# A change to a kernel

A Trainium2 kernel in Tile for eight cores. Each change is traced through the code before it is run; then its result is given, and at the end why.

## The inputs

From the reference program:

~~~python
kernel_name = 'mk_vit_tower_d1_tok_img1024_r4_2910c6'
~~~

The reference program's inputs, by name, type and shape, before any split over the cores:

~~~text
x: bfloat16 [32, 512, 256, 4]
L0_tok_weight: bfloat16 [256, 4]
L0_tok_weighted_sum: bfloat16 [256, 256]
L0_attn_Wq: bfloat16 [256, 256]
L0_attn_bq: bfloat16 [256]
L0_attn_Wk: bfloat16 [256, 256]
L0_attn_bk: bfloat16 [256]
L0_attn_Wv: bfloat16 [256, 256]
L0_attn_bv: bfloat16 [256]
L0_attn_Wo: bfloat16 [256, 256]
L0_attn_bo: bfloat16 [256]
L0_attn_Wpk: bfloat16 [256, 256]
L0_attn_bpk: bfloat16 [256]
L0_attn_Wpq: bfloat16 [256, 256]
L0_attn_bpq: bfloat16 [256]
L0_attn_rel_emb: bfloat16 [128, 256]
L0_attn_ln_g: bfloat16 [256]
L0_attn_ln_b: bfloat16 [256]
L0_ffn_router_w: bfloat16 [256, 8]
L0_ffn_router_b: bfloat16 [8]
L0_ffn_w1: bfloat16 [8, 256, 1024]
L0_ffn_b1: bfloat16 [8, 1024]
L0_ffn_w2: bfloat16 [8, 1024, 256]
L0_ffn_b2: bfloat16 [8, 256]
~~~

## The kernel

This version passes the check below. Parts that the changes do not touch are left out, as marked.

~~~python
import math
import numpy as np
import ml_dtypes
import concourse.bass as bass
from concourse.kernels.custom_comms import mesh
from concourse import mybir
F32 = mybir.dt.float32
BF = mybir.dt.bfloat16
U32 = mybir.dt.uint32
ALU = mybir.AluOpType
ACTF = mybir.ActivationFunctionType
AX = mybir.AxisListType
NPBF = ml_dtypes.bfloat16
GROUP = [list(range(8))]
def input_shard_spec():
    return {
        "x": (("core_a", "core_b", "hbm"), None, None, None),
        "L0_ffn_w1": (("core_a", "core_b", "hbm"), None, None),
        "L0_ffn_b1": (("core_a", "core_b", "hbm"), None),
        "L0_ffn_w2": (("core_a", "core_b", "hbm"), None, None),
        "L0_ffn_b2": (("core_a", "core_b", "hbm"), None),
    }
def _bucket(r):
    a = abs(r)
    if a <= 32:
        b = r
    else:
        b = (math.ceil(math.log(a / 32) / math.log(127 / 32) * 31 - 1e-5) + 32) * (1 if r > 0 else -1)
    return min(127, max(0, b + 64))
# ... lines 30 to 54 left out
def rstd(nc, t):
    nc.scalar.activation(out=t[:], in_=t[:], func=ACTF.Ln)
    nc.scalar.activation(out=t[:], in_=t[:], func=ACTF.Exp, scale=-0.5)
class K:
    pass
def load_consts(tc, k, pool, sp):
    nc = tc.nc
    cs = _consts()
    ident = cs.pop("ident")
    early = {n: cs.pop(n) for n in ("gx", "gy", "e2")}
    for group, where in (({"ident": ident}, pool), (early, sp), (cs, pool)):
        w = sum(v.shape[1] for v in group.values())
        t = where.tile([128, w], BF, name="c_" + next(iter(group)))
# ... lines 68 to 75 left out
    k.idf = pool.tile([128, 128], F32, name="c_idf")
    nc.gpsimd.tensor_copy(k.idf[:], k.ident)
def load_weights(tc, k, ins, pool):
    nc = tc.nc
    for n in ("Wq", "Wk", "Wv", "Wo", "Wpk", "Wpq"):
        t = pool.tile([128, 2, 256], BF, name="w_" + n)
        nc.gpsimd.dma_start(out=t[:], in_=ins["L0_attn_" + n][:, :].rearrange("(a p) f -> p a f", p=128))
        setattr(k, n, t)
def setup_tables(tc, k, ins, keep, sp):
    nc = tc.nc
    V = nc.vector
    if True:
        pp = k.pp
        rel = sp.tile([128, 256], BF, name="rel")
        nc.scalar.dma_start(out=rel[:], in_=ins["L0_attn_rel_emb"][:, :])
        bc = {}
        for n in ("ln_g", "ln_b", "bpk", "bpq"):
            t = sp.tile([128, 256], BF, name="bc_" + n)
            nc.scalar.dma_start(out=t[:], in_=ins["L0_attn_" + n][:].partition_broadcast(128))
            bc[n] = t
        st = sp.tile([128, 6], F32, name="st")
        mv = sp.tile([128, 2], F32, name="mv")
        V.bn_stats(out=st[:], in_=rel[:])
        V.bn_aggr(out=mv[:], in_=st[:])
        rs = sp.tile([128, 1], F32, name="rs")
        V.tensor_scalar(out=rs[:], in0=mv[:, 1:2], scalar1=1e-5, scalar2=None, op0=ALU.add)
        rstd(nc, rs)
        re0 = sp.tile([128, 256], F32, name="re0")
        V.tensor_scalar(out=re0[:], in0=rel[:], scalar1=mv[:, 0:1], scalar2=rs[:], op0=ALU.subtract, op1=ALU.mult)
        V.tensor_tensor(out=re0[:], in0=re0[:], in1=bc["ln_g"][:], op=ALU.mult)
        re = sp.tile([128, 256], BF, name="re")
# ... lines 107 to 110 left out
        pt = pp.tile([128, 4, 256], BF, name="pt", tag="sm")
        for a in range(2):
            nc.tensor.transpose(pt[:, 0, a * 128:(a + 1) * 128], re[:, a * 128:(a + 1) * 128], k.ident)
        reT = sp.tile([128, 256], BF, name="reT")
        V.tensor_copy(reT[:], pt[:, 0, :])
        P = {}
        for n in ("pk", "pq"):
            yield
            ps = pp.tile([128, 256], F32, name="ps_" + n, tag="sm")
            W = k.Wpk if n == "pk" else k.Wpq
            for a in range(2):
                nc.tensor.matmul(ps[:], reT[:, a * 128:(a + 1) * 128], W[:, a, :], start=(a == 0), stop=(a == 1))
            t = sp.tile([128, 256], BF, name="t_" + n)
            V.tensor_tensor(out=t[:], in0=ps[:], in1=bc["b" + n][:], op=ALU.add)
            P[n] = t
        k.tabX = nc.dram_tensor("tabX", [256, 512], BF)
        k.tabY = nc.dram_tensor("tabY", [16, 32, 512], BF)
        zr = sp.tile([128, 16, 136], BF, name="zr")
# ... lines 129 to 132 left out
        k.pds = [[nc.dram_tensor(f"pd{i}_{t}", [4, 128, 512], BF) for t in range(4)] for i in range(3)]
        dpk = sp.tile([128, 2], F32, name="dpk")
        for n, g, dram in (("pk", k.gx, k.tabX), ("pq", k.gy, k.tabY)):
            for a in range(2):
                yield
                yield
                ps = pp.tile([128, 512], F32, name="ps_tab", tag="sm")
                nc.tensor.matmul(ps[:], P[n][:, a * 128:(a + 1) * 128], g[:], start=True, stop=True)
                t = sp.tile([128, 512], BF, name="t_tab", bufs=2)
# ... lines 142 to 148 left out
        cols = sp.tile([128, 2, 3, 8], BF, name="cols")
        yield
        ps2 = pp.tile([128, 2, 2], F32, name="ps2", tag="sm")
        for a in range(2):
            nc.tensor.matmul(ps2[:, a, :], P["pq"][:, a * 128:(a + 1) * 128], k.e2, start=True, stop=True)
        pq2 = sp.tile([128, 2, 2], F32, name="pq2")
# ... lines 155 to 159 left out
        k.WqE = keep.tile([128, 2, 16, 32], BF, name="WqE")
        k.WkE = keep.tile([128, 2, 16, 32], BF, name="WkE")
# ... lines 162 to 164 left out
        for W, E, lo, hi in ((k.Wq, k.WqE, 0, 1), (k.Wk, k.WkE, 1, 3)):
# ... lines 166 to 168 left out
            wT = sp.tile([128, 2, 256], BF, name="wT" + nm)
            yield
            pt = pp.tile([128, 4, 256], BF, name="pt", tag="sm")
# ... lines 172 to 176 left out
            pe = pp.tile([128, 2, 16, 3], F32, name="pe", tag="sm")
# ... lines 178 to 184 left out
        bcol = sp.tile([128, 2, 2], BF, name="bcol")
# ... lines 186 to 188 left out
        pd = pp.tile([1, 3, 16, 4], F32, name="pd", tag="sm")
# ... lines 190 to 198 left out
        brow = sp.tile([128, 16, 4, 32], F32, name="brow")
        nc.scalar.dma_start(out=brow[0:96:32].rearrange("v h r d -> v (h r d)"), in_=bc0[:, :])
        brb = sp.tile([1, 2, 256], BF, name="brb")
# ... lines 202 to 209 left out
        bd = nc.dram_tensor("bext_rows", [48, 128], F32)
        nc.sync.dma_start(out=bd[:, :].rearrange("(v a) b -> v (a b)", v=3), in_=brow[0:96:32].rearrange("v h r d -> v (h r d)"))
        k.bext = keep.tile([128, 48], F32, name="bext")
        brt = sp.tile([48, 128], F32, name="brt")
# ... lines 214 to 218 left out
        pb = pp.tile([128, 48], F32, name="pb", tag="sm")
        nc.tensor.transpose(pb[:], brt[:], k.idf[0:48, 0:48])
        V.tensor_copy(k.bext[:], pb[:])
        k.rowm = keep.tile([128, 2], F32, name="rowm")
# ... lines 223 to 225 left out
        k.ksc = keep.tile([128, 2], F32, name="ksc")
# ... lines 227 to 231 left out
        k.WoP = keep.tile([128, 8, 256], BF, name="WoP")
        for b in range(4):
            nc.sync.dma_start(out=k.WoP[32 * b:32 * b + 32, :, :], in_=ins["L0_attn_Wo"][:, :].rearrange("(i r) o -> r i o", r=32))
        bvb = sp.tile([128, 2, 2], BF, name="bvb")
# ... lines 236 to 238 left out
        po = pp.tile([128, 2], F32, name="po", tag="sm")
# ... lines 240 to 242 left out
        k.bo2 = keep.tile([128, 2], F32, name="bo2")
# ... lines 244 to 247 left out
def put_values(nc, k, t, pv):
    src = pv[:].rearrange("p u (i o d) -> p u i o d", o=2, d=16)
    dst = k.Va[:, t:t + 2, :, :].rearrange("p u (i o) r -> p u i o r", o=2)
    for o in range(2):
        nc.scalar.copy(dst[:, :, :, o, 16 * o:16 * o + 16], src[:, :, :, o, :])
def tok_stage(tc, k, ins, sp, side):
    nc = tc.nc
    V = nc.vector
    T = nc.tensor
    pp = k.pp
    wd = sp.tile([128, 2, 4], F32, name="wd")
    V.tensor_copy(wd[:], k.wdb[:])
    wsT = sp.tile([128, 2, 256], BF, name="wsT")
# ... lines 261 to 263 left out
    def trans(c, n):
        if n == 0:
            xts[c] = sp.tile([128, 2, 4, 512], BF, name="xT", bufs=2)
        i, d = n // 4, n % 4
        if d % 2 == 0:
            pxs[c] = pp.tile([128, 1024], BF, name="px", bufs=2)
# ... lines 270 to 279 left out
    def mix(c, u):
        a, d = u // 4, u % 4
        cs = slice(c * 512, (c + 1) * 512)
        ph = pp.tile([128, 512], F32, name="ph", bufs=3)
        for i in range(2):
            T.matmul(ph[:], wsT[:, i, a * 128:(a + 1) * 128], xts[c][:, i, d, :], start=(i == 0), stop=(i == 1))
        if d == 0:
            nc.scalar.activation(out=k.hT[:, a, cs], in_=ph[:], func=ACTF.Copy, scale=wd[:, a, 0:1])
        else:
            V.scalar_tensor_tensor(out=k.hT[:, a, cs], in0=ph[:], scalar=wd[:, a, d:d + 1], in1=k.hT[:, a, cs], op0=ALU.mult, op1=ALU.add)
    def norm(c):
        cs = slice(c * 512, (c + 1) * 512)
        hb = sp.tile([128, 2, 512], BF, name="hb", bufs=2)
        sq = sp.tile([128, 2, 512], BF, name="sq", bufs=2)
        pm = pp.tile([128, 512], F32, name="pm")
        p2 = pp.tile([128, 512], F32, name="p2", tag="p2")
# ... lines 296 to 301 left out
        ms = sp.tile([128, 512], F32, name="ms", bufs=2)
        m2 = sp.tile([128, 512], F32, name="m2", bufs=2)
# ... lines 304 to 307 left out
        for a in range(2):
            xc = sp.tile([128, 512], F32, name="xc", bufs=2)
            nc.gpsimd.tensor_tensor(out=xc[:], in0=k.hT[:, a, cs], in1=ms[:], op=ALU.subtract)
            V.tensor_tensor(out=k.xh[:, a, cs], in0=xc[:], in1=m2[:], op=ALU.mult)
    def values(c, t):
        pv = pp.tile([128, 2, 256], F32, name="pv", tag="p2")
        for u in range(2):
            for a in range(2):
                o = c * 512 + (t + u) * 128
                T.matmul(pv[:, u, :], k.xh[:, a, o:o + 128], k.Wv[:, a, :], start=(a == 0), stop=(a == 1), skip_group_check=True)
        put_values(nc, k, c * 4 + t, pv)
    with tc.manual_schedule(engines={mybir.EngineType.PE}):
        pw = pp.tile([128, 1024], BF, name="px", bufs=2)
# ... lines 321 to 326 left out
        for c in range(4):
            for u in range(8):
                mix(c, u)
                if c < 3:
                    trans(c + 1, u)
                if c > 0 and u == 2:
                    norm(c - 1)
                if c > 1 and u < 2:
                    values(c - 2, 2 * u)
                next(side, None)
# ... lines 337 to 339 left out
def attention(tc, k, mode="plain", flag=None):
    nc = tc.nc
    V = nc.vector
    T = nc.tensor
# ... lines 344 to 346 left out
    with tc.sbuf_pool(name="atts", bufs=1) as sp, tc.psum_pool(name="attp", bufs=1) as pp:
        ALL = (0, 4)
        def project(W, h, bs, tag="prep"):
            p = pp.tile([128, 512], F32, name="prep", tag=tag)
            for a in range(2):
                for b in range(*bs):
                    T.matmul(p[32 * b:32 * b + 32, :], W[:, a, h, :], k.xh[:, a, b * 512:(b + 1) * 512], start=(a == 0), stop=(a == 1), skip_group_check=True)
            return p
        def prep_q(h, st, bs=ALL):
            pq = project(k.WqE, h, bs, "prep" if bs == ALL else "cx")
            if bs[0] == 0:
                st.qs = k.qs0 if h == 0 else sp.tile([128, 512], BF, name="qs", bufs=4)
# ... lines 359 to 368 left out
        def spread_q(h, st, bs):
            if bs[0] == 0:
                st.rep = sp.tile([128, 4, 512], BF, name="rep", bufs=2)
                st.Qd = sp.tile([128, 4, 512], BF, name="dgq", bufs=3)
            rep = st.rep
            n = bs[1] - bs[0]
            a0 = qd[h][:, :, :]
            nc.sync.dma_start(out=rep[:, bs[0]:bs[1], :].rearrange("p b t -> p (b t)"), in_=bass.AP(tensor=a0.tensor, offset=512 * bs[0], ap=[[0, 8], [2048, 16], [1, 512 * n]]))
            m = k.rmask
            mb = bass.AP(tensor=m.tensor, offset=m.offset, ap=[list(m.ap[0]), [0, 64], [1, 8]])
            for b in range(*bs):
                eng = V if h == 0 and b > 0 else nc.gpsimd
                eng.tensor_tensor(out=st.Qd[:, b, :].rearrange("p (g r) -> p g r", r=8), in0=rep[:, b, :].rearrange("p (g r) -> p g r", r=8), in1=mb, op=ALU.mult)
        def prep_k(h, st, bs=ALL):
            pk = project(k.WkE, h, bs)
            if bs[0] == 0:
                st.KR = k.KR0 if h == 0 else sp.tile([128, 512], BF, name="KR", bufs=4)
                st.KL = k.KL0 if h == 0 else sp.tile([128, 256], BF, name="KL", bufs=4)
                st.Y = sp.tile([128, 4, 4, 384], BF, name="Y", bufs=3)
            r = slice(32 * bs[0], 32 * bs[1])
            V.tensor_scalar(out=st.KR[r, :], in0=pk[r, :], scalar1=k.ksc[r, 0:1], scalar2=k.bext[r, 16 + h:17 + h], op0=ALU.mult, op1=ALU.add)
            if bs != ALL:
                nc.scalar.activation(out=st.KL[r, :], in_=pk[r, 256:512], func=ACTF.Identity, scale=k.ksc[r, 1:2], bias=k.bext[r, 32 + h:33 + h])
                return
            V.tensor_scalar(out=st.KL[r, :], in0=pk[r, 256:512], scalar1=k.ksc[r, 1:2], scalar2=k.bext[r, 32 + h:33 + h], op0=ALU.mult, op1=ALU.add)
        def tables(h):
            st = K()
            st.h = h
            st.TY = k.TY0 if h == 0 else sp.tile([128, 377], BF, name="TY", bufs=3)
            a0 = k.tabY[:, :, :]
            nc.sync.dma_start(out=st.TY[:], in_=bass.AP(tensor=a0.tensor, offset=h * 32 * 512, ap=[[0, 4], [512, 32], [1, 377]]))
            st.WX = k.WX0 if h == 0 else sp.tile([128, 504], BF, name="WX", bufs=3)
            a0 = k.tabX[:, :]
            nc.sync.dma_start(out=st.WX[:], in_=bass.AP(tensor=a0.tensor, offset=h * 16 * 512, ap=[[1, 8], [512, 16], [1, 504]]))
            return st
        def pmat(st, kt, b, out):
            T.matmul(out, st.KR[32 * b:32 * b + 32, kt * 128:(kt + 1) * 128], st.TY[32 * b:32 * b + 32, :], start=True, stop=True)
        def bank(i):
            return pp.tile([128, 4, 128], F32, name=f"ps{i}")[:].rearrange("p a b -> p (a b)")[:, 0:377]
        def pfast(st, bs):
            for kt in range(4):
                y = (k.ht, k.tl)[kt // 2][:].rearrange("p j b d -> p (j b d)")[:, 1508 * (kt % 2):1508 * (kt % 2) + 1508].rearrange("p (b v) -> p b v", b=4)
                tiles = [bank(b) for b in range(*bs) if kt % 2 == 0 or b not in (1, 2)]
                if kt % 2:
                    py = pp.tile([128, 2, 512], F32, name="py")
                    tiles[1:1] = [py[:, 0, 0:377], py[:, 1, 0:377]]
                for b in range(*bs):
                    pmat(st, kt, b, tiles[b])
                nc.scalar.copy(y[:, 0, :], tiles[0])
                if kt % 2:
                    V.tensor_copy(y[:, 1:3, :], py[:, :, 0:377])
                else:
                    V.tensor_copy(y[:, 1, :], tiles[1])
                    (nc.scalar.copy if bs != ALL else V.tensor_copy)(y[:, 2, :], tiles[2])
                if bs == ALL:
                    nc.scalar.copy(y[:, 3, :], tiles[3])
                pstore(st, kt, y, bs, False)
        def plast(st):
            y = sp.tile([128, 4, 377], BF, name="ysb", bufs=3)
            for kt in range(4):
                t = bank(kt)
                pmat(st, kt, 3, t)
                if kt % 2:
                    V.tensor_copy(y[:, kt, :], t)
                else:
                    nc.scalar.copy(y[:, kt, :], t)
                pstore(st, kt, y[:, kt:kt + 1, :], (3, 4), False)
        def pstage(st, kt, bp):
            if bp == 0:
                st.ysb = sp.tile([128, 4, 377], BF, name="ysb", bufs=3)
            py = pp.tile([128, 2, 512], F32, name="py")
            for i in range(2):
                b = 2 * bp + i
                T.matmul(py[:, i, 0:377], st.KR[32 * b:32 * b + 32, kt * 128:(kt + 1) * 128], st.TY[32 * b:32 * b + 32, :], start=True, stop=True)
            V.tensor_copy(st.ysb[:, 2 * bp:2 * bp + 2, :], py[:, :, 0:377])
            if bp == 1:
                pstore(st, kt, st.ysb, ALL, True)
        def pstore(st, kt, y, bs, reads):
            dram = k.pds[st.h % 3][kt]
            nc.sync.dma_start(out=dram[bs[0]:bs[1], :, 0:377].rearrange("b k v -> k b v"), in_=y[:, 0:bs[1] - bs[0], :])
            if reads:
                flush()
            j0, j1 = (128 if kt == 0 else 0), (256 if kt == 3 else 384)
            a0 = dram[:, :, :]
            k.later.append(lambda: nc.sync.dma_start(out=st.Y[:, kt, bs[0]:bs[1], j0:j1], in_=bass.AP(tensor=a0.tensor, offset=127 + j0 + 65536 * bs[0], ap=[[511, 128], [65536, bs[1] - bs[0]], [1, j1 - j0]])))
        def flush():
            todo, k.later = k.later, []
            for f in todo:
                f()
        groups = [
            (9, 0, [(0, 3), (1, 3), (3, 0), (3, 1)]),
            (1, 3, [(0, 1), (1, 2), (2, 3), (0, 2)]),
            (0, 4, [(0, 0), (1, 1), (2, 2), (3, 3)]),
            (-1, 3, [(1, 0), (2, 1), (3, 2), (2, 0)]),
        ]
        def qk(st, c, banks, late):
            for i in range(4):
                for b in range(4):
                    if ((b + c) % 4 == 0) != late:
                        continue
                    if i == 0:
                        banks[b] = pp.tile([128, 4, 128], F32, name=f"ps{b}")
                    kt, qt = groups[(b + c) % 4][2][i]
                    rows = slice(32 * b, 32 * b + 32)
                    lhsT = st.KL[rows, kt * 128 - 256:kt * 128 - 128] if qt < kt - 1 else st.KR[rows, kt * 128:(kt + 1) * 128]
                    T.matmul(banks[b][:, i, :], lhsT, st.qs[rows, qt * 128:(qt + 1) * 128], start=(i == 0), stop=True, skip_group_check=True)
        def bias(st, c, banks, mid):
            probs = [None] * 4
            kw = dict(start=False, stop=True, skip_group_check=True)
            for j in (1, 2, 0, 3):
                b = (j - c) % 4
                d, n, blocks = groups[j]
                if j == 0:
                    mid()
                ps = banks[b]
                if n:
                    kt0, qt0 = blocks[0]
                    for gl in range(16):
                        o = 8 * (16 * d + gl)
                        mv = st.Qd[:, b, :].rearrange("p (t q) -> p t q", q=128)[:, qt0:qt0 + n, 8 * gl:8 * gl + 8]
                        T.matmul(ps[:, 0:n, 8 * gl:8 * gl + 8], st.WX[:, 248 - o:376 - o], mv, **kw)
                    o = 128 * (d + 1)
                    T.matmul(ps[:, 0:n, :], k.ident, st.Y[:, kt0:kt0 + n, b, o:o + 128], **kw)
                if mode == "max":
                    for i, (kt, qt) in enumerate(blocks):
                        m = st.mx[:, b, qt * 128:(qt + 1) * 128]
                        V.tensor_tensor(out=m, in0=m, in1=ps[:, i, :], op=ALU.max)
                    continue
                pr = sp.tile([128, 4, 128], BF, name="pr", bufs=10)
                nc.scalar.activation(out=pr[:], in_=ps[:], func=ACTF.Exp, scale=scale)
                probs[b] = pr
            return probs
        def row_max(st):
            mc = sp.tile([128, 16], F32, name="mc", bufs=2)
            for b in range(4):
                mt = pp.tile([128, 4, 128], F32, name="cx")
                for qt in range(4):
                    T.transpose(mt[:, qt, :], st.mx[:, b, qt * 128:(qt + 1) * 128], k.idf[:])
                V.tensor_reduce(out=mc[:, 4 * b:4 * b + 4], in_=mt[:], axis=AX.X, op=ALU.max)
            mh = sp.tile([128, 2, 16], BF, name="mh", bufs=2)
            V.tensor_scalar(out=mc[:], in0=mc[:], scalar1=-1.0, scalar2=None, op0=ALU.mult)
            V.tensor_copy(mh[:, 0, :], mc[:])
            V.tensor_tensor(out=mh[:, 1, :], in0=mc[:], in1=mh[:, 0, :], op=ALU.subtract)
            mp = pp.tile([32, 128], BF, name="prep")
            T.transpose(mp[:], mh[:].rearrange("p i c -> p (i c)"), k.ident)
            mr = sp.tile([32, 128], BF, name="mr", bufs=2)
            V.tensor_copy(mr[:], mp[:])
            nc.sync.dma_start(out=k.mq[st.h, :, :, :].rearrange("i b (t q) -> (i b t) q", q=128), in_=mr[:])
        def ctx(st, c, probs):
            if mode == "max":
                if c == 3:
                    row_max(st)
                return
            if c == 0:
                st.cx = pp.tile([128, 512], F32, name="cx")
            for i in range(4):
                for b in range(4):
                    kt, qt = groups[(b + c) % 4][2][i]
                    T.matmul(st.cx[32 * b:32 * b + 32, qt * 128:(qt + 1) * 128], k.Va[:, b * 4 + kt, st.h, :], probs[b][:, i, :], start=(c == 0 and i == 0), stop=True, skip_group_check=True)
            if c == 3:
                cx = st.cx
                sh = sp.tile([128, 512], F32, name="sh")
                odd = st.h % 2
                V.stream_shuffle(out=sh[:], in_=cx[:], mask=shufs[odd])
                if mode == "plain":
                    k.later.append(lambda: nc.sync.dma_start(out=k.chk[:, st.h, :], in_=sh[0:128:32, :]))
                ls = sp.tile([128, 512], F32, name="ls")
                nc.scalar.activation(out=ls[:], in_=sh[:], func=ACTF.Ln)
                nc.scalar.activation(out=ls[:], in_=ls[:], func=ACTF.Exp, scale=-1.0)
                i = st.h // 2
                if odd:
                    cb = sp.tile([128, 512], BF, name="cb", bufs=2)
                    V.scalar_tensor_tensor(out=cb[:], in0=cx[:], scalar=k.rowm[:, 1:2], in1=ls[:], op0=ALU.mult, op1=ALU.mult)
                    eng = V if i == 7 else nc.gpsimd
                    eng.tensor_tensor(out=k.cn[:, i, :], in0=k.cn[:, i, :], in1=cb[:], op=ALU.add)
                else:
                    V.scalar_tensor_tensor(out=k.cn[:, i, :], in0=cx[:], scalar=k.rowm[:, 0:1], in1=ls[:], op0=ALU.mult, op1=ALU.mult)
        with tc.manual_schedule(engines={mybir.EngineType.PE, mybir.EngineType.SP, mybir.EngineType.Pool}):
            sts = {}
            k.later = []
            sts[0] = tables(0)
            prep_k(0, sts[0], (0, 3))
            prep_q(0, sts[0], (0, 3))
            pfast(sts[0], (0, 3))
            sts[1] = tables(1)
            k.later.pop(0)()
            prep_k(0, sts[0], (3, 4))
            prep_q(0, sts[0], (3, 4))
            plast(sts[0])
            flush()
            prep_k(1, sts[1])
            prep_q(1, sts[1])
            pfast(sts[1], ALL)
            def values(t, tag):
                pv = pp.tile([128, 2, 256], F32, name="pv", tag=tag)
                for u in range(2):
                    for a in range(2):
                        o = (t + u) * 128
                        T.matmul(pv[:, u, :], k.xh[:, a, o:o + 128], k.Wv[:, a, :], start=(a == 0), stop=(a == 1), skip_group_check=True)
                put_values(nc, k, t, pv)
            if mode == "plain":
                for t in (8, 10, 12, 14):
                    values(t, ("prep", "cx")[t // 2 % 2])
            todo = [(h, kt, bp) for h in range(2, 16) for kt in range(4) for bp in range(2)]
            def pnext():
                if not todo or 2 not in sts:
                    flush()
                else:
                    h, kt, bp = todo.pop(0)
                    pstage(sts[h], kt, bp)
            prev = None
            for h in range(16):
                st = sts[h]
                if mode == "max":
                    st.mx = sp.tile([128, 4, 512], F32, name="mx")
                    nc.gpsimd.memset(st.mx[:], -3.0e38)
                for c in range(4):
                    banks = {}
                    qk(st, c, banks, False)
                    pnext()
                    def mid():
                        qk(st, c, banks, True)
                        pnext()
                    probs = bias(st, c, banks, mid)
                    if prev is not None:
                        ctx(*prev)
                    prev = (st, c, probs)
                    if h + 2 < 16:
                        if c == 0:
                            sts[h + 2] = tables(h + 2)
                            prep_k(h + 2, sts[h + 2])
                        if c == 1:
                            prep_q(h + 2, sts[h + 2])
                    if mode == "plain" and c == 2 and 4 <= h < 12:
                        split(nc, k, (h - 4) // 4, (h - 4) % 4)
            ctx(*prev)
            flush()
            if mode != "max":
                return first_half(tc, k, pp, flag and (lambda pp: flag(tc, k, pp, sp)))
def split(nc, k, a, b):
    cs = slice(b * 512, (b + 1) * 512)
    G = nc.gpsimd
    G.tensor_scalar(out=k.hT[:, a, cs], in0=k.hT[:, a, cs], scalar1=k.bo2[:, a:a + 1], scalar2=None, op0=ALU.add)
    G.tensor_copy(k.hi[:, a, cs], k.hT[:, a, cs])
    G.tensor_tensor(out=k.lo[:, a, cs], in0=k.hT[:, a, cs], in1=k.hi[:, a, cs], op=ALU.subtract)
def out_proj(tc, k, pss, jj):
    T = tc.nc.tensor
    kw = dict(stop=True, skip_group_check=True)
    for b in range(4):
        for u in range(2):
            o = 512 * b + 128 * (2 * jj + u)
            for a in range(2):
                for i, x in enumerate((k.hi, k.lo)):
                    T.matmul(pss[b][:, u, a * 128:(a + 1) * 128], x[:, a, o:o + 128], k.ident, start=(u == 0 and a == 0 and i == 0), **kw)
    for i in range(8):
        for u in range(2):
            o = 128 * (2 * jj + u)
            for b in range(4):
                T.matmul(pss[b][:, u, :], k.cn[32 * b:32 * b + 32, i, o:o + 128], k.WoP[32 * b:32 * b + 32, i, :], start=False, **kw)
def first_half(tc, k, pp, flag):
    nc = tc.nc
    pss = [pp.tile([128, 4, 128], F32, name=f"ps{b}")[:].rearrange("p (u a) q -> p u (a q)", u=2) for b in range(4)]
    out_proj(tc, k, pss, 0)
    flagged = flag(pp) if flag else None
    for b in range(4):
        nc.vector.tensor_copy(k.h32[:, 0:2, b, :], pss[b])
        nc.scalar.copy(k.ht[:, 0:2, b, :], pss[b])
    return nc.values_load(flagged[0:1, 0:1], min_val=0, max_val=1) if flag else None
def unsafe(tc, k, pp, sp):
    nc = tc.nc
    V = nc.vector
    junk = sp.tile([128, 256], BF, name="chkj")
    cnt = sp.tile([128, 2], BF, name="chkc")
    c = k.chk[:].rearrange("p h t -> p (h t)")
    with nc.allow_low_precision(reason="integers up to 256"):
        V.tensor_scalar(out=junk[:], in0=c, scalar1=2.0 ** -60, scalar2=0.0, op0=ALU.is_ge, op1=ALU.add, accum_out=cnt[:, 0:1])
        V.tensor_scalar(out=junk[:], in0=c, scalar1=2.0 ** 60, scalar2=0.0, op0=ALU.is_le, op1=ALU.add, accum_out=cnt[:, 1:2])
    pf = pp.tile([128, 512], F32, name="prep")[:, 0:1]
    for i in range(2):
        nc.tensor.matmul(pf, k.ones, cnt[:, i:i + 1], start=(i == 0), stop=(i == 1))
    flag = sp.tile([128, 1], U32, name="flag")
    V.tensor_scalar(out=flag[:], in0=pf, scalar1=65535.5, scalar2=None, op0=ALU.is_lt)
    return flag
def front(tc, ins, k, keep, tail=None):
    nc = tc.nc
    nc.scalar.preload_act_table_set("natural_log_exp_and_others")
    k.ht = keep.tile([128, 4, 4, 256], BF, name="ht")
    with tc.sbuf_pool(name="mid", bufs=1) as mid:
        k.hT = mid.tile([128, 2, 2048], F32, name="hT")
        k.h32 = k.hT[:].rearrange("p a (j b d) -> p (a j) b d", j=2, d=256)
        k.xc = mid.tile([128, 8192], BF, name="xc_")
        k.xh = k.xc[:, 0:4096].rearrange("p (a t) -> p a t", a=2)
        k.cn = k.xc[:, 4096:8192].rearrange("p (i t) -> p i t", i=8)
        k.Va = mid.tile([128, 16, 16, 32], BF, name="Va")
        k.hl = mid.tile([128, 2, 2, 2048], BF, name="hl")
        k.hi, k.lo = k.hl[:, 0, :, :], k.hl[:, 1, :, :]
        k.tl = mid.tile([128, 4, 4, 256], BF, name="tl")
        k.bn = mid.tile([128, 16, 6], F32, name="bn")
        k.TY0 = mid.tile([128, 377], BF, name="TY0")
        k.WX0 = mid.tile([128, 504], BF, name="WX0")
        k.qs0 = mid.tile([128, 512], BF, name="qs0")
        k.KR0 = mid.tile([128, 512], BF, name="KR0")
        k.KL0 = mid.tile([128, 256], BF, name="KL0")
        k.chk = mid.tile([128, 16, 16], F32, name="chk")
        k.qd = [nc.dram_tensor(f"qd{h}", [32, 4, 512], BF) for h in range(16)]
        k.mq = nc.dram_tensor("mq", [16, 2, 4, 512], BF)
        with tc.sbuf_pool(name="pres", bufs=1) as sp, tc.psum_pool(name="pre", bufs=1) as k.pp:
            consts = load_consts(tc, k, keep, sp)
            next(consts)
            k.wsr = sp.tile([128, 2, 256], BF, name="wsr")
            nc.scalar.dma_start(out=k.wsr[:], in_=ins["L0_tok_weighted_sum"][:, :].rearrange("(a p) i -> p a i", p=128))
            k.wdb = sp.tile([128, 2, 4], BF, name="wdb")
            nc.scalar.dma_start(out=k.wdb[:], in_=ins["L0_tok_weight"][:, :].rearrange("(a p) d -> p a d", p=128))
            k.xs = []
            for c in range(4):
                xt = sp.tile([128, 4, 256, 4], BF, name="xt", bufs=4)
                nc.sync.dma_start(out=xt[:], in_=ins["x"][c, :, :, :].rearrange("(t p) i d -> p t i d", p=128))
                k.xs.append(xt)
                if c == 0:
                    for _ in consts:
                        pass
            load_weights(tc, k, ins, keep)
            nc.gpsimd.memset(k.Va[:], 1.0)
            tok_stage(tc, k, ins, sp, setup_tables(tc, k, ins, mid, sp))
        load_ffn(tc, k, ins, keep)
        bad = attention(tc, k, flag=unsafe)
        with tc.If(bad):
            attention(tc, k, "max")
            attention(tc, k, "shift")
        tail()
def load_ffn(tc, k, ins, keep):
    nc = tc.nc
    k.w1 = keep.tile([128, 2, 1024], BF, name="w1")
    nc.gpsimd.dma_start(out=k.w1[:], in_=ins["L0_ffn_w1"][0, :, :].rearrange("(a p) f -> p a f", p=128))
    k.w2 = keep.tile([128, 8, 256], BF, name="w2")
    nc.gpsimd.dma_start(out=k.w2[:], in_=ins["L0_ffn_w2"][0, :, :].rearrange("(a p) f -> p a f", p=128))
    b1 = keep.tile([128, 8], BF, name="b1b")
    nc.gpsimd.dma_start(out=b1[:], in_=ins["L0_ffn_b1"][0, :].rearrange("(a p) -> p a", p=128))
    k.b1 = keep.tile([128, 8], F32, name="b1")
    nc.gpsimd.tensor_copy(k.b1[:], b1[:])
    k.b2 = keep.tile([128, 256], BF, name="b2")
    nc.gpsimd.dma_start(out=k.b2[:], in_=ins["L0_ffn_b2"][0, :].partition_broadcast(128))
    k.rwb = keep.tile([128, 2, 8], BF, name="rwb")
    nc.gpsimd.dma_start(out=k.rwb[:], in_=ins["L0_ffn_router_w"][:, :].rearrange("(a p) e -> p a e", p=128))
    k.rb = keep.tile([128, 8], BF, name="rb")
    nc.gpsimd.dma_start(out=k.rb[:], in_=ins["L0_ffn_router_b"][:].partition_broadcast(128))
def bc(ap, dims):
    return bass.AP(tensor=ap.tensor, offset=ap.offset, ap=[list(ap.ap[0])] + dims)
def parts3(nc, sp, src, n):
    g = [sp.tile([128, n], BF, name=f"g{i}") for i in range(3)]
    r1 = sp.tile([128, n], F32, name="r1")
    nc.gpsimd.tensor_copy(g[0][:], src)
    nc.gpsimd.tensor_tensor(out=r1[:], in0=src, in1=g[0][:], op=ALU.subtract)
    nc.gpsimd.tensor_copy(g[1][:], r1[:])
    nc.gpsimd.tensor_tensor(out=g[2][:], in0=r1[:], in1=g[1][:], op=ALU.subtract)
    return g
def slots_short(tc, k, sp, pp, v, ix, w, sl):
    nc = tc.nc
    V = nc.vector
    N = v.shape[1]
    T = 7
    thr = sp.tile([128, T], F32, name="sthr")
    lo = sp.tile([128, 1], F32, name="slo")
    base_t = sp.tile([128, T], F32, name="sbt")
    cmp = sp.tile([128, T, N], BF, name="scmp")
    cnt = sp.tile([128, T], F32, name="scnt")
    nj = sp.tile([128, T], F32, name="snj")
    ns = sp.tile([128, 1], F32, name="sns")
    V.memset(lo[:], 0.0)
    step = 0.125
    V.tensor_scalar(out=thr[:], in0=k.iota[:, 1:T + 1], scalar1=step, scalar2=None, op0=ALU.mult)
    g = parts3(nc, sp, v[:], N)
    cf = sp.tile([128, N], BF, name="cf")
    for it in range(7):
        V.tensor_tensor(out=cmp[:], in0=bc(v[:], [[0, T], [1, N]]), in1=bc(thr[:], [[1, T], [0, N]]), op=ALU.is_ge)
        if it < 6:
            V.tensor_scalar(out=base_t[:], in0=k.iota[:, 1:T + 1], scalar1=step / 8, scalar2=lo[:], op0=ALU.mult, op1=ALU.add)
        pc = pp.tile([128, T, N], F32, name="pcs", tag="sm")
        nc.tensor.matmul(pc[:], k.ones, cmp[:], start=True, stop=True)
        if it < 3:
            V.max_index(out=ix[:, 8 * it:8 * it + 8], in_max=v[:, 8 * it:8 * it + 8], in_values=w[it])
        V.tensor_reduce(out=cnt[:], in_=pc[:], axis=AX.X, op=ALU.add)
        V.tensor_scalar(out=nj[:], in0=cnt[:], scalar1=511.5, scalar2=0.0, op0=ALU.is_ge, op1=ALU.add, accum_out=ns[:])
        if it < 6:
            V.scalar_tensor_tensor(out=thr[:], in0=bc(ns[:], [[0, T]]), scalar=step, in1=base_t[:], op0=ALU.mult, op1=ALU.add)
        V.scalar_tensor_tensor(out=lo[:], in0=ns[:], scalar=step, in1=lo[:], op0=ALU.mult, op1=ALU.add)
        step /= 8
    m = sp.tile([128, N], F32, name="sm_")
    rc = sp.tile([128, 2], BF, name="src")
    with nc.allow_low_precision(reason="integers up to 24"):
        V.tensor_scalar(out=m[:], in0=v[:], scalar1=lo[:], scalar2=0.0, op0=ALU.is_ge, op1=ALU.add, accum_out=rc[:, 0:1])
    V.tensor_scalar(out=rc[:, 1:2], in0=m[:, N - 1:N], scalar1=1024.0, scalar2=None, op0=ALU.mult)
    pb = pp.tile([128, 2], F32, name="spb", tag="sm")
    nc.tensor.matmul(pb[:, 0:1], k.ltri, rc[:, 0:1], start=True, stop=True)
    for i in range(2):
        nc.tensor.matmul(pb[:, 1:2], k.ones, rc[:, i:i + 1], start=(i == 0), stop=(i == 1))
    flag = sp.tile([128, 1], U32, name="sflag")
    pos = sp.tile([128, N], F32, name="spos")
    V.scalar_tensor_tensor(out=pos[:], in0=k.iota[:, 0:N], scalar=pb[:, 0:1], in1=m[:], op0=ALU.add, op1=ALU.mult)
    V.scalar_tensor_tensor(out=pos[:], in0=m[:], scalar=-1.0, in1=pos[:], op0=ALU.add, op1=ALU.add)
    bq = sp.tile([128, 3, N], F32, name="sbq")
    V.tensor_tensor(out=bq[:], in0=bc(pos[:], [[0, 3], [1, N]]), in1=bc(k.cut, [[1, 3], [0, N]]), op=ALU.is_ge)
    V.tensor_tensor(out=bq[:, 0, :], in0=bq[:, 0, :], in1=bq[:, 1, :], op=ALU.add)
    bqb = sp.tile([128, N], BF, name="sbqb")
    V.tensor_tensor(out=bqb[:], in0=bq[:, 0, :], in1=bq[:, 2, :], op=ALU.add)
    abb = sp.tile([128, N], BF, name="sabb")
    V.scalar_tensor_tensor(out=abb[:], in0=bqb[:], scalar=-128.0, in1=pos[:], op0=ALU.mult, op1=ALU.add)
    V.tensor_scalar(out=flag[:], in0=pb[:, 1:2], scalar1=512.0, scalar2=None, op0=ALU.not_equal)
    nc.gpsimd.tensor_copy(cf[:], ix[:])
    ohB = sp.tile([128, N, 4], BF, name="sohB")
    V.tensor_tensor(out=ohB[:], in0=bc(k.iota, [[0, N], [1, 4]]), in1=bc(bqb[:], [[1, N], [0, 4]]), op=ALU.is_equal)
    R = sp.tile([128, N, 5, 4], BF, name="sR")
    for i, x in enumerate((bc(cf[:], [[1, N], [0, 4]]), bc(k.part, [[0, N], [1, 4]]), bc(g[0][:], [[1, N], [0, 4]]), bc(g[1][:], [[1, N], [0, 4]]), bc(g[2][:], [[1, N], [0, 4]]))):
        nc.gpsimd.tensor_tensor(out=R[:, :, i, :], in0=ohB[:], in1=x, op=ALU.mult)
    pg = pp.tile([128, 20], F32, name="spg", tag="sm")
    for c in range(0, N, 8):
        oh = sp.tile([128, 8, 128], BF, name="soh", bufs=2)
# ... lines 786 to 790 left out
def slots_long(tc, k, pp, s, sl):
    nc = tc.nc
    V = nc.vector
    with tc.sbuf_pool(name="longs", bufs=1) as sp:
        T = 7
        lo = sp.tile([128, 1], F32, name="lo")
        V.memset(lo[:], 0.0)
        thr = sp.tile([128, T], F32, name="thr")
        base_t = sp.tile([128, T], F32, name="base_t")
        cnt = sp.tile([128, T], BF, name="cnt")
        junk = sp.tile([128, T, 128], BF, name="junk", tag="ohA", bufs=2)
        ns = sp.tile([128, 1], F32, name="ns")
        nj = sp.tile([128, T], F32, name="nj")
        half = sp.tile([128, 128], BF, name="half")
        nc.gpsimd.memset(half[:], -0.5)
        off = sp.tile([128, T], BF, name="off")
# ... lines 807 to 810 left out
        for it in range(10):
# ... lines 812 to 820 left out
            pc = pp.tile([128, T], F32, name="pc", tag="sm")
# ... lines 822 to 829 left out
        m = sp.tile([128, 128], F32, name="m")
        V.tensor_scalar(out=m[:], in0=s, scalar1=lo[:], scalar2=None, op0=ALU.is_ge)
        inc = sp.tile([128, 128], F32, name="inc")
        V.tensor_tensor_scan(out=inc[:], data0=k.ones, data1=m[:], initial=0.0, op0=ALU.mult, op1=ALU.add)
        rc = sp.tile([128, 1], BF, name="rc")
        V.tensor_copy(rc[:], inc[:, 127:128])
        pb = pp.tile([128, 1], F32, name="pbase", tag="sm")
        nc.tensor.matmul(pb[:], k.ltri, rc[:], start=True, stop=True)
        base = sp.tile([128, 1], F32, name="base")
        V.tensor_copy(base[:], pb[:])
        pos = sp.tile([128, 128], F32, name="pos")
        V.scalar_tensor_tensor(out=pos[:], in0=inc[:], scalar=base[:], in1=m[:], op0=ALU.add, op1=ALU.mult)
        V.tensor_scalar(out=pos[:], in0=pos[:], scalar1=-1.0, scalar2=None, op0=ALU.add)
        bq = sp.tile([128, 3, 128], F32, name="bq")
# ... lines 844 to 846 left out
        bqb = sp.tile([128, 128], BF, name="bqb")
        V.tensor_tensor(out=bqb[:], in0=bq[:, 0, :], in1=bq[:, 2, :], op=ALU.add)
        ab = sp.tile([128, 128], F32, name="ab")
        V.scalar_tensor_tensor(out=ab[:], in0=bqb[:], scalar=-128.0, in1=pos[:], op0=ALU.mult, op1=ALU.add)
        abb = sp.tile([128, 128], BF, name="abb")
        V.tensor_scalar(out=abb[:], in0=ab[:], scalar1=200.0, scalar2=None, op0=ALU.min)
        ohB = sp.tile([128, 128, 4], BF, name="ohB")
        V.tensor_tensor(out=ohB[:], in0=bc(k.iota, [[0, 128], [1, 4]]), in1=bc(bqb[:], [[1, 128], [0, 4]]), op=ALU.is_equal)
        g = parts3(nc, sp, s, 128)
        R = sp.tile([128, 128, 5, 4], BF, name="R")
        for i, v in enumerate((bc(k.iota, [[1, 128], [0, 4]]), bc(k.part, [[0, 128], [1, 4]]), bc(g[0][:], [[1, 128], [0, 4]]), bc(g[1][:], [[1, 128], [0, 4]]), bc(g[2][:], [[1, 128], [0, 4]]))):
            V.tensor_tensor(out=R[:, :, i, :], in0=ohB[:], in1=v, op=ALU.mult)
        pg = pp.tile([128, 5, 4], F32, name="pg", tag="sm")
        for c in range(0, 128, 8):
            ohA = sp.tile([128, 8, 128], BF, name="ohA", bufs=2)
# ... lines 862 to 865 left out
def post(tc, ins, outs, k):
    nc = tc.nc
    V = nc.vector
    out2 = outs[0][:, :, :].rearrange("b s d -> (b s) d")
    outv = out2.rearrange("(r b j p) d -> j p r b d", r=8, b=4, j=4)
    with tc.sbuf_pool(name="posts", bufs=1) as sp, tc.psum_pool(name="postp", bufs=1) as pp:
        pS = pp.tile([128, 8], F32, name="pS", tag="sm")
        for a in range(2):
            nc.tensor.matmul(pS[:], k.mean, k.rwb[:, a, :], start=(a == 0), stop=(a == 1))
        rwf = sp.tile([128, 2, 8], F32, name="rwf")
        rwc = sp.tile([128, 2, 16], BF, name="rwc")
# ... lines 877 to 880 left out
        pl = pp.tile([128, 16, 16], F32, name="pl")
        bufs = [sp.tile([128, 8, 4, 256], BF, name="eh")[:]]
# ... lines 883 to 885 left out
        def gather(jj, stream):
            outs_ = [bufs[j].rearrange("p r b d -> p r (b d)") for j in jj]
            with tc.collective(replica_groups=GROUP, shared_outs=outs_, sems=len(jj), stream=stream) as cc:
                incs = [cc.remote_dma_broadcast_einops(o, k.ht[:, j, :, :].rearrange("p b d -> p (b d)"), remote_sem=r, repeat="R P F -> S P R F") for j, o, r in zip(jj, outs_, cc.sems)]
                for o, r, i in zip(outs_, cc.sems, incs):
                    cc.wait_inc(r, i, acquire=[o])
        def logits(j, bp):
            pt = pp.tile([128, 2, 4, 128], BF, name="pt", bufs=2)
            for i in range(2):
                for a in range(2):
                    for n, x in enumerate((k.ht, k.tl)):
                        nc.tensor.transpose(pt[:, i, 2 * n + a, :], x[:, j, 2 * bp + i, a * 128:(a + 1) * 128], k.ident)
            tT = sp.tile([128, 2, 4, 128], BF, name="tT", bufs=3)
            if bp == 0:
                nc.scalar.copy(tT[:], pt[:])
            else:
                V.tensor_copy(tT[:], pt[:])
            for i in range(2):
                t = 4 * (2 * bp + i) + j
                for a in range(2):
                    nc.tensor.matmul(pl[:, t, :], tT[:, i, a, :], rwc[:, a, :], start=(a == 0), stop=True, skip_group_check=True)
# ... lines 907 to 911 left out
        for j in range(2):
            for b in range(4):
                V.bn_stats(out=k.bn[:, 4 * b + j, :], in_=k.h32[:, j, b, :])
            for bp in range(2):
                logits(j, bp)
        pss = [pp.tile([128, 2, 256], F32, name=f"wo{b}", tag=("px", "ph")[b // 2], bufs=2) for b in range(4)]
        out_proj(tc, k, pss, 1)
# ... lines 919 to 922 left out
        for j in range(2, 4):
            for b in range(4):
                V.bn_stats(out=k.bn[:, 4 * b + j, :], in_=pss[b][:, j - 2, :])
            for bp in range(2):
                logits(j, bp)
        lg = sp.tile([128, 16, 16], F32, name="lg")
        V.tensor_copy(lg[:], pl[:])
        mv = sp.tile([128, 16, 2], F32, name="mvh")
        for t in range(16):
            V.bn_aggr(out=mv[:, t, :], in_=k.bn[:, t, :])
        rs = sp.tile([128, 16], F32, name="rs2")
        V.tensor_scalar(out=rs[:], in0=mv[:, :, 1], scalar1=1e-5, scalar2=None, op0=ALU.add)
        rstd(nc, rs)
        z = sp.tile([128, 16, 8], F32, name="z")
# ... lines 937 to 939 left out
        mx = sp.tile([128, 16], F32, name="mx")
        V.tensor_reduce(out=mx[:], in_=z[:], axis=AX.X, op=ALU.max)
        V.tensor_tensor(out=z[:], in0=z[:], in1=bc(mx[:], [[1, 16], [0, 8]]), op=ALU.subtract)
        ez = sp.tile([128, 16, 8], F32, name="ez")
# ... lines 944 to 946 left out
        sc = sp.tile([128, 8, 16], F32, name="sc")
        V.tensor_tensor(out=sc[:].rearrange("p e t -> p t e"), in0=ez[:], in1=bc(mx[:], [[1, 16], [0, 8]]), op=ALU.mult)
        scx = sp.tile([128, 8, 16], F32, name="scx")
        mesh.tile_mesh_alltoall_device(tc, scx[:], sc[:], replica_groups=GROUP, stream="s")
        gather((3,), "h3")
        seen = nc.dram_tensor("seen", [128, 4], F32)
# ... lines 953 to 958 left out
        N = 24
        v = sp.tile([128, N], F32, name="v")
        ix = sp.tile([128, N], U32, name="ix")
        w = [s] + [sp.tile([128, 128], F32, name=f"rest{i}")[:] for i in range(2)]
# ... lines 963 to 966 left out
        sl = sp.tile([128, 5, 4], F32, name="sl")
# ... lines 968 to 970 left out
        idf = sp.tile([128, 4], F32, name="idf")
        V.scalar_tensor_tensor(out=idf[:], in0=sl[:, 0, :], scalar=128.0, in1=sl[:, 1, :], op0=ALU.mult, op1=ALU.add)
        idb = sp.tile([128, 8], BF, name="idb")
        idu = idb[:].bitcast(U32)
        V.tensor_copy(idu, idf[:])
        G = sp.tile([128, 4], F32, name="G")
        V.tensor_tensor(out=G[:], in0=sl[:, 3, :], in1=sl[:, 4, :], op=ALU.add)
        V.tensor_tensor(out=G[:], in0=G[:], in1=sl[:, 2, :], op=ALU.add)
        pay = sp.tile([128, 4, 256], BF, name="pay")
        ida = sp.tile([128, 8, 8], BF, name="ida")
        every = [sp.tile([128, 8, 256], BF, name=f"every{j}") for j in range(4)]
# ... lines 982 to 984 left out
        xT = sp.tile([128, 2, 512], BF, name="xT2")
        xgs = []
        for j in range(4):
            xg = sp.tile([128, 256], BF, name="xg", bufs=4)
# ... lines 989 to 991 left out
        for j in range(4):
            xg = xgs[j]
            st = sp.tile([128, 6], F32, name="st2", bufs=4)
            mv = sp.tile([128, 2], F32, name="mv2", bufs=4)
            V.bn_stats(out=st[:], in_=xg[:])
            V.bn_aggr(out=mv[:], in_=st[:])
            r = sp.tile([128, 1], F32, name="r2", bufs=4)
            V.tensor_scalar(out=r[:], in0=mv[:, 1:2], scalar1=1e-5, scalar2=None, op0=ALU.add)
            rstd(nc, r)
            xn = sp.tile([128, 256], BF, name="xn", bufs=4)
            V.tensor_scalar(out=xn[:], in0=xg[:], scalar1=mv[:, 0:1], scalar2=r[:], op0=ALU.subtract, op1=ALU.mult)
            pxs.append(xn)
        with tc.manual_schedule(engines={mybir.EngineType.PE}):
            hot = pp.tile([128, 256], F32, name="hot", tag="pt", bufs=2)
            for j, n in ((0, 9), (1, 5), (2, 4), (3, 2)):
                for i in range(n):
                    nc.tensor.matmul(hot[:], k.ident, xgs[j][:], start=True, stop=True, skip_group_check=True)
                px = pp.tile([128, 2, 128], BF, name="px", bufs=2)
# ... lines 1010 to 1012 left out
            h1 = sp.tile([128, 8, 512], BF, name="h1")
            for f in range(8):
                ph = pp.tile([128, 512], F32, name="ph", tag=("ph", "px")[f // 2 % 2], bufs=2)
# ... lines 1016 to 1021 left out
            for j in range(4):
                po = pp.tile([128, 256], F32, name="po", tag=("pt", "ph")[j % 2], bufs=2)
                for f in range(8):
                    nc.tensor.matmul(po[:], h1[:, f, j * 128:(j + 1) * 128], k.w2[:, f, :], start=(f == 0), stop=(f == 7))
                eo = sp.tile([128, 256], F32, name="eo", bufs=2)
# ... lines 1027 to 1032 left out
        tm = sp.tile([128, 8, 4], U32, name="tm")
        V.tensor_scalar(out=tm[:], in0=idv, scalar1=127, scalar2=None, op0=ALU.bitwise_and)
        tf = sp.tile([128, 8, 4], BF, name="tf")
        V.tensor_copy(tf[:], tm[:])
        pe = pp.tile([1, 2, 8, 4], F32, name="pends", tag="sm")
        for i, col in enumerate((0, 127)):
            nc.tensor.matmul(pe[:, i, :, :], k.ident[:, col:col + 1], tf[:], start=True, stop=True, skip_group_check=True)
        ends = sp.tile([1, 2, 8, 4], F32, name="ends")
        V.tensor_copy(ends[:], pe[:])
        hit = sp.tile([1, 7, 2], F32, name="hit")
        V.tensor_tensor(out=hit[:], in0=ends[:, 1, 1:8, 0:2], in1=ends[:, 0, 0:7, 2:4], op=ALU.is_ge)
        hits = sp.tile([1, 1], F32, name="hits")
        V.tensor_reduce(out=hits[:], in_=hit[:].rearrange("p a b -> p (a b)"), axis=AX.X, op=ALU.add)
        clear = sp.tile([1, 1], U32, name="clear")
# ... lines 1047 to 1051 left out
        def scatter(free):
            done = []
            for e in range(8):
                for j in range(4):
                    d = nc.gpsimd.indirect_dma_start(out=out2, out_offset=bass.IndirectOffsetOnAxis(ap=idv[:, e, j:j + 1], axis=0), in_=every[j][:, e, :], in_offset=None, compute_op=ALU.add)
                    for f, i, g in done:
                        if free(e - f, j, i):
                            tc.declare_no_dep(d.ins, g.ins, reason="distinct tokens")
                    done.append((e, j, d))
        with tc.If(fast) as cond:
            scatter(lambda n, j, i: n == 0 or n == 1 and i >= j + 2)
        with cond.Else():
            scatter(lambda n, j, i: n == 0)
def kernel(tc, ins, outs):
    with tc.sbuf_pool(name="keep", bufs=1) as keep:
        k = K()
        front(tc, ins, k, keep, lambda: post(tc, ins, outs, k))
~~~

## The check

Each version is built for the chip and then run in the instruction-level simulator with its race detector on. The run must end, and the outputs must be finite and agree with the reference within bounds. A version can fail by a data race, a semaphore race, a deadlock, NaN or inf, wrong values, a read of memory that it has not written, or a refusal by the build. The simulator fills memory that was never written with NaN and refuses most reads of bytes that still belong to an earlier tile. Tile gives a tile its slot at its first write; tiles of one tag take their slots in the order in which the code first writes them, while other ready work may be reordered; a deadlock over slots is found when the kernel is built.

## Change 1, to the kernel above

~~~diff
--- before.py
+++ after.py
@@ -571,11 +571,11 @@
                     values(t, ("prep", "cx")[t // 2 % 2])
             todo = [(h, kt, bp) for h in range(2, 16) for kt in range(4) for bp in range(2)]
             def pnext():
-                if not todo or 2 not in sts:
+                if not todo or (h == 0 and c < 2):
                     flush()
                 else:
-                    h, kt, bp = todo.pop(0)
-                    pstage(sts[h], kt, bp)
+                    i, kt, bp = todo.pop(0)
+                    pstage(sts[i], kt, bp)
             prev = None
             for h in range(16):
                 st = sts[h]
~~~

### Trace

1. One hunk, inside `pnext` in `attention`. The guard `2 not in sts` becomes `(h == 0 and c < 2)`, and the unpacked name `h` becomes `i`, so `h` and `c` now come from the enclosing loops. Work that moves: every `pstage` call, meaning PSUM tag `py`, SBUF tags `ysb` and `Y`, reads of `KR` and `TY`, DRAM `k.pds`, and the `k.later` list. No shape, operand or pool size changes.

2. Do the names resolve? `for h in range(16)` and `for c in range(4)` are statements of `attention` itself, so both are closure cells. `pnext` is called only inside both loops, directly and through `mid()`. With `i, kt, bp = todo.pop(0)`, `h` is no longer local to `pnext`, so no unbound local arises. The list comprehension's `h` has its own scope. Closed by the rename.

3. Count the calls. Two per `c`, eight per head, 128 in all, numbered 0 to 127. Before, calls 0 and 1 flush, because `sts[h + 2] = tables(h + 2)` at h=0 comes after bias of c=0; pops start at call 2. After, calls 0 to 3 flush and the 112 pops occupy calls 4 to 115. Calls 116 to 127 flush. The whole stream is two calls later, parity kept: the even call is bp=0, the odd one bp=1.

4. Does `sts[i]` exist at each pop? Head H pops at calls 8(H-2)+4 to 8(H-2)+11, that is from head H-2 c=2 to head H-1 c=1. `tables(H)` and `prep_k(H, ...)` run at head H-2 c=0. First: call 4 is h=0, c=2, sts[2] made at c=0. Last: head 15 starts at call 108, h=13, c=2, made at h=13 c=0. Closed, with one `c` of extra slack.

5. Is `Y` loaded before bias reads it? A load appended by `pstore(..., True)` goes out with the next flush, two calls later. Head 2: stores at calls 5, 7, 9, 11; loads at 7, 9, 11, 13. Call 13 is h=1, c=2, in `mid()`. The first read is h=2, c=0, after call 16. Middle, head 8: last load at call 61, h=7 c=2; first read after call 64. Head 15: last store at call 115 (h=14, c=1), and call 116 finds `todo` empty and flushes; first read after call 120. Later than before, still ahead of the reader in every case.

6. Head 1's loads come from `pfast(sts[1], ALL)` with `reads` False, so four wait in `k.later`. Call 0 flushes them at h=0 c=0, as before. Calls 1 to 3 find the list empty; head 0's `chk` lambda is appended only at h=1 c=0.

7. `sh` has one slot and its DMA is deferred. Head 0's `sh` is written in `ctx` at h=1 c=0, after call 9. Call 11 is bp=1 and flushes. The next `sh` write is at h=2 c=0, after call 17. For head 14, written at h=15 c=0, calls 122 and on flush. Each read is traced before the overwrite.

8. Slot cycles. `Y` has three: Y[3] is first written at call 15 (h=1, c=3) and takes Y[0]'s slot, last read at h=0 c=3. `TY` has three pool tiles, starting with head 1: TY[5] is written at h=3 c=0 and replaces TY[2], now last read at call 11, h=1 c=1. `KR` has four: KR[5] at h=3 replaces KR[1], still last read by `qk` at h=1. All releases precede in program order, and the manual PE, SP and Pool orders follow that order, so no wait points forward.

9. `ysb` rotates three, opened at bp=0 and stored at the next call. `py` stays one slot, freed by `V.tensor_copy(st.ysb[...])`. `k.pds[H % 3][kt]` is next stored by head H+3, 24 calls later, while its load follows its store by two. Spacing is unaltered.

10. The "max" and "shift" passes use the same counts; `k.later` is reset and flushed at the end. `_consts` does not enter `pnext`.

11. Forecast: a pass. The riskiest access is head 15's final `Y` load, now issued at call 116; it is closed by `if not todo` flushing at h=14 c=2, before the h=15 bias reads.

Verdict before the run: it passes the check (chance of passing: 95 in 100).

### Result

The version passed the check.

## Why change 1 passed

A near version read memory that it had not written, or went out of bounds:

~~~text
concourse.bass_interp.WorkerFailure: Worker process crashed during simulation: 1 (exit code 1), 2 (exit code 1), 3 (exit code 1), 4 (exit code 1), 5 (exit code 1), 6 (exit code 1), 7 (exit code 1), 8 (exit code 1)
Worker 1 raised RuntimeError: Attempt to read data for sbuf tensor Y_1100 (id: 127) accessed memory that's potentially conflicting with
- xt_136 (line 684, id: 27)
(The other workers' errors are in this exception's `raised`, and on stderr.)
~~~

From that version to this one:

~~~diff
--- before.py
+++ after.py
@@ -572,5 +572,5 @@
             todo = [(h, kt, bp) for h in range(2, 16) for kt in range(4) for bp in range(2)]
             def pnext():
-                if not todo or h == 0:
+                if not todo or (h == 0 and c < 2):
                     flush()
                 else:
~~~

`bias` reads `st.Y` where each `pstage` load must already have been issued. A load is only appended to `k.later` by `pstore(..., True)`. The next store call, two `pnext` calls later, issues it; once `todo` is empty, the idle call right after the store does. This rule comes from the code.

With `(h == 0 and c < 2)`, pops run from call 4. Head 2 stores at calls 5, 7, 9, 11 and loads at 7, 9, 11, 13. Call 13 is h=1, c=2, and its first `bias` read follows call 16.

The near version's `h == 0` makes eight calls flush. Head 2 then pops at calls 8 to 15, so its kt=3 load waits until call 17. Call 17 is the `mid()` of h=2, c=0, and call 16 is a bp=0 pop that flushes nothing. `for j in (1, 2, 0, 3)` reaches `mid()` only at `j == 0`. Before that, `j == 2` has `n` = 4 and reads `st.Y[:, kt0:kt0 + n, b, o:o + 128]`, kt=3 included.

Those bytes still belonged to `xt`, as the message says of `Y_1100`; that this is head 2's tile is likely. The condition `c < 2` starts the stream four calls earlier and prevents this.

On a chip. No chip run of this version is shown, and a pass in the simulator leaves that open.

The trace in hindsight. Step 5 decided it: last load at call 13, first read after call 16, the same spacing at head 8 (61 and 64), and one call more at head 15 (116 and 120), whose last load goes out one call after its store instead of two. The recount agrees, including 112 pops at calls 4 to 115.

Step 11 names head 15's final load as the riskiest, but that is the least sensitive one: under `h == 0` its last store falls at call 119 and `if not todo` flushes at call 120, before the reads. Heads 2 to 14 would be late there; past the first failure this is not run. The result settles the slot and `sh` questions of steps 7 and 8 for the simulator.

To carry over. When a software-pipelined stream with deferred loads is started later, count for a middle item the call that issues its last load against the first read. Include where inside the consumer the flushing call sits, since an idle tail can hide the fault for the last item.
